# Hand-synchronised two-phase kernel: gated latent cross-attention pipelined with MX weight quantisation, then an MX-quantised gated FFN

A Trainium2 kernel in raw Bass, reviewed for correctness before it was run.

## The reference

~~~python
import numpy as np
import jax
import jax.numpy as jnp
def _softmax(x, axis=-1):
    return jax.nn.softmax(x, axis=axis)
def _gelu(x):
    return jax.nn.gelu(x, approximate=True)
def _silu(x):
    return jax.nn.silu(x)
def _sigmoid(x):
    return jax.nn.sigmoid(x)
def _layernorm(x, axis=-1, eps=1e-05):
    m = jnp.mean(x, axis=axis, keepdims=True)
    v = jnp.var(x, axis=axis, keepdims=True)
    return (x - m) / jnp.sqrt(v + eps)
def _scatter_add(tgt, idx, src, axis=0):
    return tgt.at[idx].add(src)
def _segment_sum(src, seg, n):
    return jax.ops.segment_sum(src, seg, n)
kernel_name = 'mk_flamingo_gated_d1_seqx_r8_c8734d'
def setup_inputs(seed: int=0):
    np.random.seed(seed)
    _w = jnp.asarray
    def _rec_inputs():
        import jax
        import jax.numpy as jnp
        _rk = jax.random.key(seed)
        x = -0.000125 + 0.9999 * jax.random.normal(jax.random.fold_in(_rk, 1), (16, 128, 256), jnp.float32)
        _lenS = 128 - jax.random.randint(jax.random.fold_in(_rk, 7), (16,), 0, max(1, 128 // 4) + 1, jnp.int32)
        _lenS2 = 128 - jax.random.randint(jax.random.fold_in(_rk, 8), (16,), 0, max(1, 128 // 4) + 1, jnp.int32)
        _ctx_2048P = jax.random.normal(jax.random.fold_in(_rk, 11), (16, 16, 256), jnp.float32)
        _ctx_2048c = jax.random.dirichlet(jax.random.fold_in(_rk, 511), 0.3 * jnp.ones((16,), jnp.float32), (16, 128))
        _ctx_2048t = jnp.einsum('bsk,bkd->bsd', _ctx_2048c, _ctx_2048P)
        _ctx_2048t = _ctx_2048t * jax.lax.rsqrt(jnp.mean(jnp.square(_ctx_2048t)) + 1e-12) * 0.953939
        ctx_2048 = -1.52775e-05 + 0.999936 * (_ctx_2048t + 0.3 * jax.random.normal(jax.random.fold_in(_rk, 611), (16, 128, 256), jnp.float32))
        _g = jax.random.normal(jax.random.fold_in(_rk, 9001), (2, 1), jnp.float32)
        _g = jnp.sign(_g) * jnp.maximum(jnp.abs(_g), 1.0) + (_g == 0) * 1.0
        g_xattn = _g[0]
        g_ffn = _g[1]
        return (x, ctx_2048, g_xattn, g_ffn)
    x, ctx_2048, g_xattn, g_ffn = _rec_inputs()
    def _L0_xattn_setup():
        import jax, jax.numpy as jnp
        import numpy as np
        B, DIM1, DIM2, LATENT, T = (16, 128, 128, 64, 256)
        LN_EPS = 1e-05
        key = jax.random.key(seed)
        ks = jax.random.split(key, 8)
        def xavier(k, shape):
            fan_out, fan_in = shape
            std = float(np.sqrt(2.0 / (fan_in + fan_out)))
            return jax.random.normal(k, shape, dtype=jnp.float32) * std
        return {'input1': jax.random.normal(ks[0], (B, DIM1, T), dtype=jnp.float32), 'input2': jax.random.normal(ks[1], (B, DIM2, T), dtype=jnp.float32), 'theta_w': xavier(ks[2], (LATENT, DIM2)), 'theta_b': jnp.zeros((LATENT,), jnp.float32), 'phi_w': xavier(ks[3], (LATENT, DIM1)), 'phi_b': jnp.zeros((LATENT,), jnp.float32), 'g_w': xavier(ks[4], (LATENT, DIM1)), 'g_b': jnp.zeros((LATENT,), jnp.float32), 'ln_gamma': jnp.ones((LATENT, T), jnp.float32), 'ln_beta': jnp.zeros((LATENT, T), jnp.float32), 'out_w': xavier(ks[5], (DIM2, LATENT)), 'out_b': jnp.zeros((DIM2,), jnp.float32)}
    _L0_xattn_all = _L0_xattn_setup()
    _L0_xattn_in = {k: v for k, v in _L0_xattn_all.items() if k in ('theta_w', 'theta_b', 'phi_w', 'phi_b', 'g_w', 'g_b', 'ln_gamma', 'ln_beta', 'out_w', 'out_b')}
    del _L0_xattn_all
    def _L0_ffn_setup():
        import jax, jax.numpy as jnp
        import numpy as np
        BLOCK = 32
        SCALE_EMAX = 127.0
        def _quantize_elem(x, ebits, mfrac, max_norm):
            ax = jnp.abs(x)
            priv = jnp.floor(jnp.log2(jnp.where(ax == 0, 1.0, ax)))
            min_exp = float(-2 ** (ebits - 1) + 2)
            priv = jnp.maximum(priv, min_exp)
            scale = jnp.exp2(priv - mfrac)
            q = jnp.round(x / scale) * scale
            return jnp.clip(q, -max_norm, max_norm)
        def _quantize_mx(x, ebits, mfrac, emax_elem, max_norm):
            shp = x.shape
            xb = x.reshape(shp[:-1] + (shp[-1] // BLOCK, BLOCK))
            amax = jnp.max(jnp.abs(xb), axis=-1, keepdims=True)
            sexp = jnp.floor(jnp.log2(jnp.where(amax == 0, 1.0, amax))) - emax_elem
            sexp = jnp.clip(sexp, -SCALE_EMAX, SCALE_EMAX)
            scale = jnp.exp2(sexp)
            q = _quantize_elem(xb / scale, ebits, mfrac, max_norm) * scale
            return q.reshape(shp)
        def _q_act(x):
            return _quantize_mx(x, 2, 3.0, 2.0, 7.5)
        def _q_w(w):
            return _quantize_mx(w, 2, 1.0, 2.0, 6.0)
        def _mx_linear(x, w):
            return jnp.einsum('bsh,oh->bso', _q_act(x), _q_w(w))
        key = jax.random.key(seed)
        k1, k2, k3, k4 = jax.random.split(key, 4)
        B, S, H, I = (1, 512, 256, 1024)
        x = jax.random.normal(k1, (B, S, H), dtype=jnp.float32)
        w_gate = jax.random.normal(k2, (I, H), dtype=jnp.float32) * 0.02
        w_up = jax.random.normal(k3, (I, H), dtype=jnp.float32) * 0.02
        w_down = jax.random.normal(k4, (H, I), dtype=jnp.float32) * 0.02
        return {'x': x, 'w_gate': w_gate, 'w_up': w_up, 'w_down': w_down}
    _L0_ffn_all = _L0_ffn_setup()
    _L0_ffn_in = {k: v for k, v in _L0_ffn_all.items() if k in ('w_gate', 'w_up', 'w_down')}
    del _L0_ffn_all
    return {'x': x, 'ctx_2048': ctx_2048, 'g_xattn': g_xattn, 'g_ffn': g_ffn, 'L0_xattn_theta_w': _L0_xattn_in['theta_w'], 'L0_xattn_theta_b': _L0_xattn_in['theta_b'], 'L0_xattn_phi_w': _L0_xattn_in['phi_w'], 'L0_xattn_phi_b': _L0_xattn_in['phi_b'], 'L0_xattn_g_w': _L0_xattn_in['g_w'], 'L0_xattn_g_b': _L0_xattn_in['g_b'], 'L0_xattn_ln_gamma': _L0_xattn_in['ln_gamma'], 'L0_xattn_ln_beta': _L0_xattn_in['ln_beta'], 'L0_xattn_out_w': _L0_xattn_in['out_w'], 'L0_xattn_out_b': _L0_xattn_in['out_b'], 'L0_ffn_w_gate': _L0_ffn_in['w_gate'], 'L0_ffn_w_up': _L0_ffn_in['w_up'], 'L0_ffn_w_down': _L0_ffn_in['w_down']}
def reference(x, ctx_2048, g_xattn, g_ffn, L0_xattn_theta_w, L0_xattn_theta_b, L0_xattn_phi_w, L0_xattn_phi_b, L0_xattn_g_w, L0_xattn_g_b, L0_xattn_ln_gamma, L0_xattn_ln_beta, L0_xattn_out_w, L0_xattn_out_b, L0_ffn_w_gate, L0_ffn_w_up, L0_ffn_w_down):
    import jax
    import jax.numpy as jnp
    def _L0_xattn_ref(input1, input2, theta_w, theta_b, phi_w, phi_b, g_w, g_b, ln_gamma, ln_beta, out_w, out_b):
        import jax, jax.numpy as jnp
        import numpy as np
        B, DIM1, DIM2, LATENT, T = (16, 128, 128, 64, 256)
        LN_EPS = 1e-05
        theta_x = jnp.einsum('ld,bdt->btl', theta_w, input2) + theta_b
        phi_x = jnp.einsum('ld,bdt->blt', phi_w, input1) + phi_b[:, None]
        scores = jnp.einsum('btl,bls->bts', theta_x, phi_x)
        p = jax.nn.softmax(scores, axis=-1)
        g_x = jnp.einsum('ld,bdt->btl', g_w, input1) + g_b
        t_x = jnp.einsum('bts,bsl->blt', p, g_x)
        mu = jnp.mean(t_x, axis=(1, 2), keepdims=True)
        var = jnp.var(t_x, axis=(1, 2), keepdims=True)
        h = (t_x - mu) * jax.lax.rsqrt(var + LN_EPS) * ln_gamma + ln_beta
        h = jax.nn.relu(h)
        w_t = jnp.einsum('ol,blt->bot', out_w, h) + out_b[None, :, None]
        return w_t + input2
    def _L0_ffn_ref(x, w_gate, w_up, w_down):
        import jax, jax.numpy as jnp
        import numpy as np
        BLOCK = 32
        SCALE_EMAX = 127.0
        def _quantize_elem(x, ebits, mfrac, max_norm):
            ax = jnp.abs(x)
            priv = jnp.floor(jnp.log2(jnp.where(ax == 0, 1.0, ax)))
            min_exp = float(-2 ** (ebits - 1) + 2)
            priv = jnp.maximum(priv, min_exp)
            scale = jnp.exp2(priv - mfrac)
            q = jnp.round(x / scale) * scale
            return jnp.clip(q, -max_norm, max_norm)
        def _quantize_mx(x, ebits, mfrac, emax_elem, max_norm):
            shp = x.shape
            xb = x.reshape(shp[:-1] + (shp[-1] // BLOCK, BLOCK))
            amax = jnp.max(jnp.abs(xb), axis=-1, keepdims=True)
            sexp = jnp.floor(jnp.log2(jnp.where(amax == 0, 1.0, amax))) - emax_elem
            sexp = jnp.clip(sexp, -SCALE_EMAX, SCALE_EMAX)
            scale = jnp.exp2(sexp)
            q = _quantize_elem(xb / scale, ebits, mfrac, max_norm) * scale
            return q.reshape(shp)
        def _q_act(x):
            return _quantize_mx(x, 2, 3.0, 2.0, 7.5)
        def _q_w(w):
            return _quantize_mx(w, 2, 1.0, 2.0, 6.0)
        def _mx_linear(x, w):
            return jnp.einsum('bsh,oh->bso', _q_act(x), _q_w(w))
        gate = _mx_linear(x, w_gate)
        up = _mx_linear(x, w_up)
        inter = jax.nn.silu(gate) * up
        return _mx_linear(inter, w_down)
    x = x + jnp.tanh(g_xattn[0]) * _L0_xattn_ref(_layernorm(x, axis=-1), ctx_2048, L0_xattn_theta_w, L0_xattn_theta_b, L0_xattn_phi_w, L0_xattn_phi_b, L0_xattn_g_w, L0_xattn_g_b, L0_xattn_ln_gamma, L0_xattn_ln_beta, L0_xattn_out_w, L0_xattn_out_b)
    x = x + jnp.tanh(g_ffn[0]) * _L0_ffn_ref(_layernorm(x, axis=-1), L0_ffn_w_gate, L0_ffn_w_up, L0_ffn_w_down)
    return x
_drawn_inputs = setup_inputs
def setup_inputs(seed=0):
    import zlib
    import numpy as np
    out = dict(_drawn_inputs(seed))
    spreads = {'L0_xattn_theta_b': (0.0, 0.1),
     'L0_xattn_phi_b': (0.0, 0.1),
     'L0_xattn_g_b': (0.0, 0.1),
     'L0_xattn_ln_gamma': (1.0, 0.2),
     'L0_xattn_ln_beta': (0.0, 0.1),
     'L0_xattn_out_b': (0.0, 0.1)}
    factors = {}
    for name, (base, spread) in spreads.items():
        noise = np.random.default_rng([zlib.crc32(name.encode()), seed]).standard_normal(out[name].shape)
        drawn = base * np.exp(spread * noise) if base else spread * noise
        out[name] = jnp.asarray(drawn.astype(out[name].dtype))
    for name, factor in factors.items():
        out[name] = (out[name] * factor).astype(out[name].dtype)
    return out
~~~

## The kernel

A first version; none has passed the check yet.

The kernel runs the whole gated block over eight pairs of batches on all five engines, in rolled loops with peeled ends and explicit semaphores. Phase A normalises x, does the latent cross-attention and joint layer norm, leaves the residual in `x2`, and meanwhile quantises and transposes one chunk of FFN weights per step into `wT`. Phase B normalises `x2`, quantises activations by an fp8 cast at a chosen scale, and runs gate, up and down in bf16, where the quantised values are exact. PSUM banks are shared between uses, and `wait_ge` values computed from the pair index guard each reuse.

~~~python
import concourse.bass as bass
from concourse import mybir
from contextlib import ExitStack
def gated_cross_attention_mx_ffn(nc, x, ctx_in, g_xattn, g_ffn, theta_w, theta_b, phi_w, phi_b, g_w, g_b,
                                 ln_gamma, ln_beta, out_w, out_b, w_gate, w_up, w_down, y):
    F32, BF16, I32, FP8 = mybir.dt.float32, mybir.dt.bfloat16, mybir.dt.int32, mybir.dt.float8e4
    ALU, ACT, AX = mybir.AluOpType, mybir.ActivationFunctionType, mybir.AxisListType
    B, D, T = x.shape
    L = theta_w.shape[0]
    I = w_gate.shape[0]
    P = 128
    assert D == P and 2 * L == P and B % 2 == 0 and T == 2 * P
    PAIRS = B // 2
    HT = T // P
    EPS = 1e-5
    MXB = 32
    NB = T // MXB
    GRP = I // T
    CH = I // P
    assert CH == PAIRS
    EXPONENT = 0x7F800000
    TINY = 2.0 ** -120
    stack = ExitStack()
    with stack:
        def sb(name, shape, dt=F32):
            return stack.enter_context(nc.sbuf_tensor(name, shape, dt))
        def sem(name):
            return stack.enter_context(nc.semaphore(name))
        nat_tp = sb("nat_tp", [P, D])
        nat_g = sb("nat_g", [L, D])
        nat_ow = sb("nat_ow", [P, 2, L])
        bias_theta = sb("bias_theta", [P, 1])
        bias_phi = sb("bias_phi", [P, 1])
        bias_g = sb("bias_g", [P, L])
        bias_out = sb("bias_out", [P, 1])
        gamma = sb("gamma", [P, T])
        beta = sb("beta", [P, T])
        gates = sb("gates", [P, 2])
        tanh_g = sb("tanh_g", [P, 2])
        ident = sb("ident", [P, P])
        ident16 = sb("ident16", [P, P], BF16)
        avg = sb("avg", [P, P])
        neg_half = sb("neg_half", [P, B])
        eps = sb("eps", [P, B])
        projT = sb("projT", [P, 5 * L])
        thetaT, phiT, gT = projT[:, 0:L], projT[:, L:2 * L], projT[:, 2 * L:3 * L]
        outT = projT[:, 3 * L:5 * L]
        xin = [sb(f"xin{s}", [P, 2, T]) for s in range(2)]
        cin = [sb(f"cin{s}", [P, 2, T]) for s in range(2)]
        st1 = sb("st1", [P, 2, 6])
        mv1 = [sb(f"mv1_{s}", [P, 2, 2]) for s in range(2)]
        ve1 = [sb(f"ve1_{s}", [P, 2]) for s in range(2)]
        rstd1 = [sb(f"rstd1_{s}", [P, 2]) for s in range(2)]
        xn1 = [sb(f"xn1_{s}", [P, 2, T]) for s in range(2)]
        thph = sb("thph", [P, 2, T])
        gx = [sb(f"gx{s}", [P, 2, HT, L]) for s in range(2)]
        nmax = [sb(f"nmax{s}", [P, 2 * HT]) for s in range(2)]
        rsum = [sb(f"rsum{s}", [P, 2 * HT]) for s in range(2)]
        rinv = sb("rinv", [P, 2 * HT])
        prob = [sb(f"prob{s}", [P, 2, HT, T]) for s in range(2)]
        probT = sb("probT", [P, 2, HT, T])
        st2 = sb("st2", [P, 6])
        mv2 = sb("mv2", [P, 2])
        lat_stat = sb("lat_stat", [P, 2])
        mom = [sb(f"mom{s}", [P, 2]) for s in range(2)]
        negvar = sb("negvar", [P, 1])
        ve2 = sb("ve2", [P, 1])
        rstd2 = sb("rstd2", [P, 1])
        lna = sb("lna", [P, T])
        lnb = sb("lnb", [P, T])
        hlat = sb("hlat", [P, T])
        gctx = sb("gctx", [P, 2, T])
        x2 = sb("x2", [P, B, T])
        st3 = sb("st3", [P, 2, 6])
        mv3_pair = sb("mv3_pair", [P, 2, 2])
        mv3 = sb("mv3", [P, B, 2])
        ve3 = sb("ve3", [P, B])
        rstd3 = sb("rstd3", [P, B])
        wraw = [sb(f"wraw{s}", [P, 3, T]) for s in range(2)]
        wamax = sb("wamax", [P, 3 * NB])
        wpow = sb("wpow", [P, 3 * NB])
        wscale = sb("wscale", [P, 3 * NB])
        wscale16 = [sb(f"wscale16_{s}", [P, 3 * NB], BF16) for s in range(3)]
        wrecip = [sb(f"wrecip{s}", [P, 3 * NB]) for s in range(2)]
        wy = [sb(f"wy{s}", [P, 3 * T]) for s in range(2)]
        wmagic = [sb(f"wmagic{s}", [P, 3 * T]) for s in range(2)]
        wt = sb("wt", [P, 3 * T])
        wq = [sb(f"wq{s}", [P, 3 * T]) for s in range(2)]
        wclip = sb("wclip", [P, 3, MXB, NB], BF16)
        wqb = sb("wqb", [P, 3, MXB, NB], BF16)
        wT = sb("wT", [P, 6, CH, P], BF16)
        xn3 = sb("xn3", [P, 2, T])
        amax = sb("amax", [P, 2 * I // MXB])
        apow = sb("apow", [P, 2 * I // MXB])
        ascale = sb("ascale", [P, 2 * I // MXB])
        ascale16 = sb("ascale16", [P, 2 * I // MXB], BF16)
        arecip = sb("arecip", [P, 2 * I // MXB])
        q8 = sb("q8", [P, 2 * I], FP8)
        qclip = sb("qclip", [P, 2 * I], BF16)
        xqb = sb("xqb", [P, 2, HT, P], BF16)
        xqT = [sb(f"xqT{s}", [P, 2, HT, P], BF16) for s in range(2)]
        silu = [sb(f"silu{s}", [P, I]) for s in range(2)]
        inter = sb("inter", [P, 2, I])
        iqb = sb("iqb", [P, 2, CH, P], BF16)
        iqT = [sb(f"iqT{s}", [P, CH, P], BF16) for s in range(2)]
        yout = [sb(f"yout{s}", [P, 2, T]) for s in range(2)]
        ps = stack.enter_context(nc.psum_tensor("ps", [P, 8, 512], F32))
        ps_thph = ps[:, 0, :].rearrange("p (a t) -> p a t", a=2)
        ps_g = ps[:, 7, 0:T]
        ps_tx = ps[:, 6, 0:T]
        ps_sc = ps[:, 2:4, :].rearrange("p b (a s) -> p b a s", a=HT)
        ps_pT = ps[:, 4:6, :].rearrange("p b (a t) -> p b a t", a=HT)
        ps_out = ps[:, 4:6, 0:T]
        ps_mom = ps[:, 7, T:T + 2]
        ps_wT16 = [ps[:, 4 + m // 3, 320:512].bitcast(BF16)[:, (m % 3) * P:(m % 3 + 1) * P] for m in range(6)]
        ps_wT_all = ps[:, 4:6, 320:512].bitcast(BF16)
        ps_projT = ps[:, 4, 0:5 * L]
        ps_gate = ps[:, 0:2, :].rearrange("p b n -> p (b n)")
        ps_up = ps[:, 2:4, :].rearrange("p b n -> p (b n)")
        ps_iT = [ps[:, 4 + t, :].bitcast(BF16).rearrange("p (c n) -> p c n", n=P) for t in range(2)]
        ps_xT = ps[:, 6, 0:T].bitcast(BF16).rearrange("p (c n) -> p c n", n=P)
        ps_dn = ps[:, 7, :].rearrange("p (t h) -> p t h", t=2)
        proj_in, param_in, gate_in = sem("proj_in"), sem("param_in"), sem("gate_in")
        x_in = [sem(f"x_in{s}") for s in range(2)]
        c_in = [sem(f"c_in{s}") for s in range(2)]
        w_in = [sem(f"w_in{s}") for s in range(2)]
        y_out = [sem(f"y_out{s}") for s in range(2)]
        zeroed, ident_ok, const_ok, projT_mm, projT_ok, tanh_ok = (
            sem("zeroed"), sem("ident_ok"), sem("const_ok"), sem("projT_mm"), sem("projT_ok"), sem("tanh_ok"))
        zeroed_avg, avg_ok = sem("zeroed_avg"), sem("avg_ok")
        N_PARAM = 10
        ln1_bn, ln1_mv, ln1_ve, ln1_rstd, xn1_ok = sem("ln1_bn"), sem("ln1_mv"), sem("ln1_ve"), sem("ln1_rstd"), sem("xn1_ok")
        theta_mm, phi_mm, g_mm, thph_ok, g_ok = sem("theta_mm"), sem("phi_mm"), sem("g_mm"), sem("thph_ok"), sem("g_ok")
        score_mm, max_ok, exp_ok, rinv_ok, norm_ok = sem("score_mm"), sem("max_ok"), sem("exp_ok"), sem("rinv_ok"), sem("norm_ok")
        probT_mm, probT_ok, pv_mm = sem("probT_mm"), sem("probT_ok"), sem("pv_mm")
        tx_bn, tx_mv, tx_stat, mom_mm, mom_ok, negvar_ok = (
            sem("tx_bn"), sem("tx_mv"), sem("tx_stat"), sem("mom_mm"), sem("mom_ok"), sem("negvar_ok"))
        tx_ve, tx_rstd, lna_ok, lnb_ok, hlat_ok, out_mm = (
            sem("tx_ve"), sem("tx_rstd"), sem("lna_ok"), sem("lnb_ok"), sem("hlat_ok"), sem("out_mm"))
        gctx_ok, x2pre_ok, x2_ok, ln3_bn, ln3_mv = sem("gctx_ok"), sem("x2pre_ok"), sem("x2_ok"), sem("ln3_bn"), sem("ln3_mv")
        w_amax, w_pow, w_scale, w_recip, w_y, w_exp, w_magic = (
            sem("w_amax"), sem("w_pow"), sem("w_scale"), sem("w_recip"), sem("w_y"), sem("w_exp"), sem("w_magic"))
        w_t, w_q, w_clip, w_qb, wT_mm, wT_ok = sem("w_t"), sem("w_q"), sem("w_clip"), sem("w_qb"), sem("wT_mm"), sem("wT_ok")
        ln3_aggr = sem("ln3_aggr")
        ln3_ve, ln3_rstd = sem("ln3_ve"), sem("ln3_rstd")
        xn3_ok, xa_amax, xa_pow, xa_scale, xa_recip, xa_q8, xa_clip, xq_ok = (
            sem("xn3_ok"), sem("xa_amax"), sem("xa_pow"), sem("xa_scale"), sem("xa_recip"), sem("xa_q8"), sem("xa_clip"), sem("xq_ok"))
        xqT_mm, xqT_ok = sem("xqT_mm"), sem("xqT_ok")
        gate_mm, up_mm, silu_ok, inter_ok = sem("gate_mm"), sem("up_mm"), sem("silu_ok"), sem("inter_ok")
        ia_amax, ia_pow, ia_scale, ia_recip, ia_q8, ia_clip, iq_ok = (
            sem("ia_amax"), sem("ia_pow"), sem("ia_scale"), sem("ia_recip"), sem("ia_q8"), sem("ia_clip"), sem("iq_ok"))
        iqT_mm, iqT_ok = sem("iqT_mm"), sem("iqT_ok")
        down_mm, y_ok = sem("down_mm"), sem("y_ok")
        class Pair:
            def __init__(self, j, s):
                self.j, self.s, self.k = j, s, 2 * j + s
            def shift(self, n):
                q = self.s + n
                return Pair(self.j + q // 2, q % 2)
            def exists(self):
                return not isinstance(self.k, int) or 0 <= self.k < PAIRS
            def later_than(self, n):
                return not isinstance(self.k, int) or self.k > n
            def up_to(self, n):
                return min(self.k + n + 1, PAIRS) if isinstance(self.k, int) else self.k + n + 1
            def at(self, n, size):
                return slice(n, n + size) if isinstance(n, int) else bass.ds(n, size)
            def one(self):
                return self.at(self.k, 1)
            def half(self):
                return self.at(self.j, 1)
            def batches(self):
                return self.at(2 * self.k, 2)
            def batch(self, b):
                return self.at(2 * self.k + b, 1)
        def each_step(eng, body, last, first_loop, loops):
            for n in range(first_loop):
                body(Pair(n // 2, n % 2))
            first = Pair(first_loop // 2, first_loop % 2)
            with eng.Fori(first.j, first.j + loops) as j:
                body(Pair(j, first.s))
                body(Pair(j, first.s).shift(1))
            for n in range(first_loop + 2 * loops, last + 1):
                body(Pair(n // 2, n % 2))
        A_STEPS = dict(last=PAIRS + 1, first_loop=2, loops=(PAIRS - 3) // 2)
        B_STEPS = dict(last=PAIRS, first_loop=1, loops=(PAIRS - 2) // 2)
        block = stack.enter_context(nc.Block())
        @block.sync
        def _(sp):
            for dst, src in ((nat_tp[0:L, :], theta_w), (nat_tp[L:P, :], phi_w), (nat_g[:], g_w),
                             (nat_ow[:, 0, :], out_w), (nat_ow[:, 1, :], out_w)):
                sp.dma_start(dst, src).then_inc(proj_in, 16)
            def load(q):
                if not q.exists():
                    return
                if q.later_than(1):
                    sp.wait_ge(xn1_ok, q.k - 1)
                    sp.wait_ge(x2pre_ok, q.k - 1)
                    sp.wait_ge(theta_mm, q.k - 1)
                sp.dma_start(xin[q.s][:], x[q.batches()].rearrange("b d t -> d b t")).then_inc(x_in[q.s], 16)
                sp.dma_start(cin[q.s][:], ctx_in[q.batches()].rearrange("b d t -> d b t")).then_inc(c_in[q.s], 16)
                if q.later_than(1):
                    sp.wait_ge(w_y, q.k - 1)
                for n, w in enumerate((w_gate, w_up)):
                    sp.dma_start(wraw[q.s][:, n, :],
                                 w.rearrange("(c p) h -> p c h", p=P)[:, q.one(), :]).then_inc(w_in[q.s], 16)
                sp.dma_start(wraw[q.s][:, 2, :],
                             w_down[q.s * P:(q.s + 1) * P, :].rearrange("p (c f) -> p c f", f=T)[:, q.half(), :])\
                  .then_inc(w_in[q.s], 16)
            each_step(sp, load, last=PAIRS - 1, first_loop=2, loops=(PAIRS - 2) // 2)
            def store(q):
                sp.wait_ge(y_ok, q.k + 1)
                sp.dma_start(y[q.batches()].rearrange("b d t -> d b t"), yout[q.s][:]).then_inc(y_out[q.s], 16)
            each_step(sp, store, last=PAIRS - 1, first_loop=0, loops=PAIRS // 2)
            for s in range(2):
                sp.wait_ge(y_out[s], 16 * (PAIRS // 2))
        @block.gpsimd
        def _(pool):
            g = nc.gpsimd
            g.memset(ident[:], 0.0).then_inc(zeroed, 1)
            g.memset(ident16[:], 0.0).then_inc(zeroed, 1)
            pool.wait_ge(zeroed, 2)
            for m in (ident, ident16):
                g.affine_select(out=m[:], in_=m[:], compare_op=ALU.not_equal, fill=1.0, base=0,
                                pattern=[[-1, P]], channel_multiplier=1).then_inc(ident_ok, 1)
            g.memset(neg_half[:], -0.5).then_inc(const_ok, 1)
            g.memset(eps[:], EPS).then_inc(const_ok, 1)
            pool.wait_ge(const_ok, 2)
            def rstd_x(q):
                pool.wait_ge(ln1_mv, q.k + 1)
                g.tensor_tensor(ve1[q.s][:], mv1[q.s][:, :, 1], eps[:, 0:2], ALU.add).then_inc(ln1_ve, 1)
                pool.wait_ge(ln1_ve, q.k + 1)
                g.tensor_tensor(rstd1[q.s][:], ve1[q.s][:], neg_half[:, 0:2], ALU.pow).then_inc(ln1_rstd, 1)
            def rstd_latent(q):
                pool.wait_ge(negvar_ok, q.k + 1)
                g.tensor_tensor(ve2[:], eps[:, 0:1], negvar[:], ALU.subtract).then_inc(tx_ve, 1)
                pool.wait_ge(tx_ve, q.k + 1)
                g.tensor_tensor(rstd2[:], ve2[:], neg_half[:, 0:1], ALU.pow).then_inc(tx_rstd, 1)
            def gated_residual(q):
                g.tensor_scalar(gctx[:], cin[q.s][:], bias_out[:], tanh_g[:, 0:1], ALU.add, ALU.mult).then_inc(gctx_ok, 1)
                pool.wait_ge(gctx_ok, q.k + 1)
                g.tensor_tensor(x2[:, q.batches(), :], gctx[:], xin[q.s][:], ALU.add).then_inc(x2pre_ok, 1)
            def scale_weights(q):
                pool.wait_ge(w_recip, q.k + 1)
                if q.later_than(1):
                    pool.wait_ge(w_magic, q.k - 1)
                g.tensor_tensor(wy[q.s][:].rearrange("p (n w) -> p n w", w=MXB),
                                wraw[q.s][:].rearrange("p m (n w) -> p (m n) w", w=MXB),
                                wrecip[q.s][:].unsqueeze(2).broadcast_to([P, 3 * NB, MXB]), ALU.mult).then_inc(w_y, 1)
            def round_weights(q):
                pool.wait_ge(w_magic, q.k + 1)
                g.tensor_tensor(wt[:], wy[q.s][:], wmagic[q.s][:], ALU.add).then_inc(w_t, 1)
                pool.wait_ge(w_t, q.k + 1)
                if q.later_than(1):
                    pool.wait_ge(w_clip, q.k - 1)
                g.tensor_tensor(wq[q.s][:], wt[:], wmagic[q.s][:], ALU.subtract).then_inc(w_q, 1)
            def step(q):
                if q.exists():
                    pool.wait_ge(c_in[q.s], 16 * (q.j + 1))
                    pool.wait_ge(x_in[q.s], 16 * (q.j + 1))
                if q.shift(-2).exists():
                    rstd_latent(q.shift(-2))
                if q.exists():
                    gated_residual(q)
                if q.shift(1).exists():
                    rstd_x(q.shift(1))
                if q.shift(-1).exists():
                    round_weights(q.shift(-1))
                if q.exists():
                    scale_weights(q)
            rstd_x(Pair(0, 0))
            pool.wait_ge(param_in, 16 * N_PARAM)
            pool.wait_ge(tanh_ok, 1)
            each_step(pool, step, **A_STEPS)
            pool.wait_ge(ln3_mv, PAIRS)
            g.tensor_tensor(ve3[:], mv3[:, :, 1], eps[:], ALU.add).then_inc(ln3_ve, 1)
            pool.wait_ge(ln3_ve, 1)
            g.tensor_tensor(rstd3[:], ve3[:], neg_half[:], ALU.pow).then_inc(ln3_rstd, 1)
        @block.scalar
        def _(act):
            s = nc.scalar
            for n, gate in enumerate((g_xattn, g_ffn)):
                act.dma_start(gates[:, n:n + 1], gate.partition_broadcast(P)).then_inc(gate_in, 16)
            for h in range(2):
                half = slice(h * L, (h + 1) * L)
                act.dma_start(bias_theta[half, :], theta_b.unsqueeze(1)).then_inc(param_in, 16)
                act.dma_start(bias_phi[half, :], phi_b.unsqueeze(1)).then_inc(param_in, 16)
                act.dma_start(gamma[half, :], ln_gamma).then_inc(param_in, 16)
                act.dma_start(beta[half, :], ln_beta).then_inc(param_in, 16)
            act.dma_start(bias_g[:], g_b.partition_broadcast(P)).then_inc(param_in, 16)
            act.dma_start(bias_out[:], out_b.unsqueeze(1)).then_inc(param_in, 16)
            act.wait_ge(projT_mm, 1)
            s.activation(projT[:], ps_projT, ACT.Copy).then_inc(projT_ok, 1)
            act.wait_ge(gate_in, 32)
            s.activation(tanh_g[:], gates[:], ACT.Tanh).then_inc(tanh_ok, 1)
            act.wait_ge(param_in, 16 * N_PARAM)
            def probT_out(q):
                act.wait_ge(probT_mm, q.k + 1)
                if q.later_than(0):
                    act.wait_ge(pv_mm, q.k)
                s.activation(probT[:], ps_pT, ACT.Copy).then_inc(probT_ok, 1)
            def theta_phi_out(q):
                act.wait_ge(phi_mm, q.k + 1)
                if q.later_than(0):
                    act.wait_ge(score_mm, q.k)
                s.activation(thph[:, 0, :], ps_thph[:, 0, :], ACT.Identity, bias=bias_theta[:])
                s.activation(thph[:, 1, :], ps_thph[:, 1, :], ACT.Identity, bias=bias_phi[:]).then_inc(thph_ok, 1)
            def latent_relu(q):
                act.wait_ge(lnb_ok, q.k + 1)
                if q.later_than(0):
                    act.wait_ge(out_mm, q.k)
                s.activation(hlat[:], lnb[:], ACT.Relu).then_inc(hlat_ok, 1)
            def weights_out(q):
                act.wait_ge(wT_mm, q.k + 1)
                s.activation(wT[:, :, q.one(), :].rearrange("p (b r) c n -> p b r (c n)", b=2),
                             ps_wT_all.rearrange("p b (r n) -> p b r n", n=P), ACT.Copy).then_inc(wT_ok, 1)
            def exps(q):
                act.wait_ge(max_ok, q.k + 1)
                if q.later_than(1):
                    act.wait_ge(probT_mm, q.k - 1)
                for b in range(2):
                    for t in range(HT):
                        c = b * HT + t
                        last = s.activation(prob[q.s][:, b, t, :], ps_sc[:, b, t, :], ACT.Exp, bias=nmax[q.s][:, c:c + 1],
                                            accum_out=rsum[q.s][:, c:c + 1])
                last.then_inc(exp_ok, 1)
            def step_a(q):
                if q.shift(-1).exists():
                    probT_out(q.shift(-1))
                if q.exists():
                    theta_phi_out(q)
                if q.shift(-2).exists():
                    latent_relu(q.shift(-2))
                    weights_out(q.shift(-2))
                if q.exists():
                    exps(q)
            each_step(act, step_a, **A_STEPS)
            def silu_out(q, t):
                act.wait_ge(gate_mm, 2 * q.k + t + 1)
                if q.later_than(0):
                    act.wait_ge(inter_ok, 2 * q.k + t - 1)
                s.activation(silu[t][:], ps_gate, ACT.Silu).then_inc(silu_ok, 1)
            def inner_out(q, t):
                act.wait_ge(iqT_mm, 2 * q.k + t + 1)
                if q.later_than(0):
                    act.wait_ge(down_mm, q.k)
                s.activation(iqT[t][:], ps_iT[t], ACT.Copy).then_inc(iqT_ok, 1)
            def tokens_out(q):
                act.wait_ge(xqT_mm, q.k + 1)
                if q.later_than(1):
                    act.wait_ge(up_mm, 2 * q.k - 2)
                s.activation(xqT[q.s][:].rearrange("p t h n -> p (t h) n"), ps_xT, ACT.Copy).then_inc(xqT_ok, 1)
            def step_b(q):
                if q.exists():
                    silu_out(q, 0)
                if q.shift(-1).exists():
                    inner_out(q.shift(-1), 0)
                    inner_out(q.shift(-1), 1)
                if q.exists():
                    silu_out(q, 1)
                if q.shift(1).exists():
                    tokens_out(q.shift(1))
            tokens_out(Pair(0, 0))
            each_step(act, step_b, **B_STEPS)
        @block.vector
        def _(dve):
            v = nc.vector
            v.memset(avg[:], 0.0).then_inc(zeroed_avg, 1)
            dve.wait_ge(zeroed_avg, 1)
            v.memset(avg[0:L, 0:L], 1.0 / L)
            v.memset(avg[L:P, L:P], 1.0 / L).then_inc(avg_ok, 1)
            def stats_x(q, magic):
                if q.exists():
                    dve.wait_ge(x_in[q.s], 16 * (q.j + 1))
                    for b in range(2):
                        last = v.bn_stats(st1[:, b, :], xin[q.s][:, b, :])
                    last.then_inc(ln1_bn, 1)
                    dve.wait_ge(ln1_bn, q.k + 1)
                if magic.exists():
                    weight_exponent(magic)
                if q.exists():
                    for b in range(2):
                        last = v.bn_aggr(mv1[q.s][:, b, :], st1[:, b, :])
                    last.then_inc(ln1_mv, 1)
            def apply_x(q):
                dve.wait_ge(ln1_rstd, q.k + 1)
                if q.later_than(1):
                    dve.wait_ge(g_mm, q.k - 1)
                for b in range(2):
                    last = v.tensor_scalar(xn1[q.s][:, b, :], xin[q.s][:, b, :], mv1[q.s][:, b, 0:1],
                                           rstd1[q.s][:, b:b + 1], ALU.subtract, ALU.mult)
                last.then_inc(xn1_ok, 1)
            def g_out(q):
                dve.wait_ge(g_mm, q.k + 1)
                if q.later_than(1):
                    dve.wait_ge(pv_mm, q.k - 1)
                v.tensor_tensor(gx[q.s][:].rearrange("p b h l -> p (b h) l"), ps_g.rearrange("p (n l) -> p n l", l=L),
                                bias_g[:].unsqueeze(1).broadcast_to([P, 2 * HT, L]), ALU.add).then_inc(g_ok, 1)
            def row_max(q):
                dve.wait_ge(score_mm, q.k + 1)
                v.tensor_reduce(nmax[q.s][:], ps_sc.rearrange("p b a s -> p (b a) s"), AX.X, ALU.max,
                                negate=True).then_inc(max_ok, 1)
            def normalise(q):
                dve.wait_ge(exp_ok, q.k + 1)
                v.reciprocal(rinv[:], rsum[q.s][:]).then_inc(rinv_ok, 1)
                dve.wait_ge(rinv_ok, q.k + 1)
                for b in range(2):
                    for t in range(HT):
                        c = b * HT + t
                        last = v.tensor_scalar(prob[q.s][:, b, t, :], prob[q.s][:, b, t, :], rinv[:, c:c + 1], None,
                                               ALU.mult)
                last.then_inc(norm_ok, 1)
            def latent_moments(q):
                dve.wait_ge(mom_mm, q.k + 1)
                v.tensor_copy(mom[q.s][:], ps_mom).then_inc(mom_ok, 1)
                dve.wait_ge(mom_ok, q.k + 1)
                m = mom[q.s]
                v.tensor_scalar(negvar[:], m[:, 0:1], m[:, 0:1], m[:, 1:2], ALU.mult, ALU.subtract).then_inc(negvar_ok, 1)
            def latent_norm(q):
                v.scalar_tensor_tensor(lna[:], ps_tx, mom[q.s][:, 0:1], gamma[:], ALU.subtract, ALU.mult).then_inc(lna_ok, 1)
                dve.wait_ge(lna_ok, q.k + 1)
                dve.wait_ge(tx_rstd, q.k + 1)
                if q.later_than(0):
                    dve.wait_ge(hlat_ok, q.k)
                v.scalar_tensor_tensor(lnb[:], lna[:], rstd2[:], beta[:], ALU.mult, ALU.add).then_inc(lnb_ok, 1)
            def stats_and_scales(r, w, l):
                if r.exists():
                    dve.wait_ge(out_mm, r.k + 1)
                    dve.wait_ge(x2pre_ok, r.k + 1)
                    pair = x2[:, r.batches(), :]
                    v.scalar_tensor_tensor(pair, ps_out, tanh_g[:, 0:1], pair, ALU.mult, ALU.add).then_inc(x2_ok, 1)
                    dve.wait_ge(x2_ok, r.k + 1)
                if w.exists():
                    dve.wait_ge(w_in[w.s], 48 * (w.j + 1))
                    v.tensor_reduce(wamax[:], wraw[w.s][:].rearrange("p m (n w) -> p (m n) w", w=MXB), AX.X, ALU.max,
                                    apply_absolute_value=True).then_inc(w_amax, 1)
                if r.exists():
                    for b in range(2):
                        last = v.bn_stats(st3[:, b, :], x2[:, r.batch(b), :].rearrange("p b t -> p (b t)"))
                    last.then_inc(ln3_bn, 1)
                    dve.wait_ge(ln3_bn, r.k + 1)
                if w.exists():
                    dve.wait_ge(w_amax, w.k + 1)
                    v.tensor_scalar(wpow[:].bitcast(I32), wamax[:].bitcast(I32), EXPONENT, None, ALU.bitwise_and)\
                     .then_inc(w_pow, 1)
                if r.exists():
                    for b in range(2):
                        last = v.bn_aggr(mv3_pair[:, b, :], st3[:, b, :])
                    last.then_inc(ln3_aggr, 1)
                if w.exists():
                    dve.wait_ge(w_pow, w.k + 1)
                    v.tensor_scalar(wscale[:], wpow[:], TINY, 0.25, ALU.max, ALU.mult).then_inc(w_scale, 1)
                if r.exists():
                    dve.wait_ge(ln3_aggr, r.k + 1)
                    v.tensor_copy(mv3[:, r.batches(), :], mv3_pair[:]).then_inc(ln3_mv, 1)
                if w.exists():
                    dve.wait_ge(w_scale, w.k + 1)
                    if w.later_than(1):
                        dve.wait_ge(w_y, w.k - 1)
                    v.reciprocal(wrecip[w.s][:], wscale[:]).then_inc(w_recip, 1)
                if l.exists():
                    dve.wait_ge(pv_mm, l.k + 1)
                    v.bn_stats(st2[:], ps_tx).then_inc(tx_bn, 1)
                    dve.wait_ge(tx_bn, l.k + 1)
                if w.exists():
                    v.tensor_scalar(wscale16[w.s][:], wpow[:], TINY, 0.25, ALU.max, ALU.mult)
                if l.exists():
                    v.bn_aggr(mv2[:], st2[:]).then_inc(tx_mv, 1)
                    dve.wait_ge(tx_mv, l.k + 1)
                    v.tensor_copy(lat_stat[:, 0:1], mv2[:, 0:1])
                    v.scalar_tensor_tensor(lat_stat[:, 1:2], mv2[:, 0:1], mv2[:, 0:1], mv2[:, 1:2], ALU.mult, ALU.add)\
                     .then_inc(tx_stat, 1)
            def weight_exponent(q):
                dve.wait_ge(w_y, q.k + 1)
                if q.later_than(1):
                    dve.wait_ge(w_q, q.k - 1)
                v.tensor_scalar(wmagic[q.s][:].bitcast(I32), wy[q.s][:].bitcast(I32), EXPONENT, None, ALU.bitwise_and)\
                 .then_inc(w_exp, 1)
            def weight_magic(q):
                m = wmagic[q.s][:]
                dve.wait_ge(w_exp, q.k + 1)
                v.tensor_scalar(m, m, 1.0, 1.5 * 2.0 ** 22, ALU.max, ALU.mult).then_inc(w_magic, 1)
            def weight_finish(q):
                dve.wait_ge(w_q, q.k + 1)
                v.tensor_scalar(wclip[:].rearrange("p m w n -> p m n w"),
                                wq[q.s][:].rearrange("p (m n w) -> p m n w", m=3, w=MXB), 6.0, -6.0,
                                ALU.min, ALU.max).then_inc(w_clip, 1)
                dve.wait_ge(w_clip, q.k + 1)
                if q.later_than(0):
                    dve.wait_ge(wT_mm, q.k)
                v.tensor_tensor(wqb[:], wclip[:],
                                wscale16[q.s][:].rearrange("p (m n) -> p m n", m=3).unsqueeze(2)
                                .broadcast_to([P, 3, MXB, NB]), ALU.mult).then_inc(w_qb, 1)
            def step_a(q):
                if q.shift(-2).exists():
                    latent_moments(q.shift(-2))
                if q.shift(-1).exists():
                    normalise(q.shift(-1))
                if q.exists():
                    apply_x(q)
                if q.shift(-2).exists():
                    weight_finish(q.shift(-2))
                    latent_norm(q.shift(-2))
                if q.exists():
                    g_out(q)
                stats_x(q.shift(1), q.shift(-1))
                if q.shift(-1).exists():
                    weight_magic(q.shift(-1))
                if q.exists():
                    row_max(q)
                stats_and_scales(q.shift(-2), q, q.shift(-1))
            stats_x(Pair(0, 0), Pair(0, 0).shift(-1))
            dve.wait_ge(param_in, 16 * N_PARAM)
            each_step(dve, step_a, **A_STEPS)
            def quantise(q, src, groups, dst, s_amax, s_pow, s_scale, s_recip, s_q8, s_clip, s_done):
                n = groups * T
                nb = n // MXB
                v.tensor_reduce(amax[:, 0:nb], src.rearrange("p (n w) -> p n w", w=MXB), AX.X, ALU.max,
                                apply_absolute_value=True).then_inc(s_amax, 1)
                halves = [slice(t * nb // 2, (t + 1) * nb // 2) for t in range(2)]
                dve.wait_ge(s_amax, q.k + 1)
                v.tensor_scalar(apow[:, 0:nb].bitcast(I32), amax[:, 0:nb].bitcast(I32), EXPONENT, None,
                                ALU.bitwise_and).then_inc(s_pow, 1)
                dve.wait_ge(s_pow, q.k + 1)
                v.tensor_scalar(ascale[:, 0:nb], apow[:, 0:nb], TINY, 16.0, ALU.max, ALU.mult).then_inc(s_scale, 1)
                dve.wait_ge(s_scale, q.k + 1)
                v.reciprocal(arecip[:, 0:nb], ascale[:, 0:nb]).then_inc(s_recip, 1)
                dve.wait_ge(s_recip, q.k + 1)
                v.tensor_scalar(ascale16[:, halves[0]], apow[:, halves[0]], TINY, 16.0, ALU.max, ALU.mult)
                v.tensor_tensor(q8[:, 0:n].rearrange("p (n w) -> p n w", w=MXB), src.rearrange("p (n w) -> p n w", w=MXB),
                                arecip[:, 0:nb].unsqueeze(2).broadcast_to([P, nb, MXB]), ALU.mult,
                                saturate=False).then_inc(s_q8, 1)
                dve.wait_ge(s_q8, q.k + 1)
                v.tensor_scalar(ascale16[:, halves[1]], apow[:, halves[1]], TINY, 16.0, ALU.max, ALU.mult)
                v.tensor_scalar(qclip[:, 0:n].rearrange("p (g w n) -> p g n w", g=groups, w=MXB),
                                q8[:, 0:n].rearrange("p (g n w) -> p g n w", g=groups, w=MXB), 7.5 / 64, -7.5 / 64,
                                ALU.min, ALU.max).then_inc(s_clip, 1)
                dve.wait_ge(s_clip, q.k + 1)
                if q.later_than(0):
                    dve.wait_ge(*s_done[1])
                v.tensor_tensor(dst.rearrange("p (g w n) -> p g w n", g=groups, w=MXB),
                                qclip[:, 0:n].rearrange("p (g w n) -> p g w n", g=groups, w=MXB),
                                ascale16[:, 0:nb].rearrange("p (g n) -> p g n", g=groups).unsqueeze(2)
                                .broadcast_to([P, groups, MXB, NB]), ALU.mult).then_inc(s_done[0], 1)
            def tokens(q):
                for b in range(2):
                    last = v.tensor_scalar(xn3[:, b, :], x2[:, q.batch(b), :].rearrange("p b t -> p (b t)"),
                                           mv3[:, q.batch(b), 0], rstd3[:, q.batch(b)], ALU.subtract, ALU.mult)
                last.then_inc(xn3_ok, 1)
                dve.wait_ge(xn3_ok, q.k + 1)
                quantise(q, xn3[:].rearrange("p b t -> p (b t)"), 2, xqb[:].rearrange("p b h n -> p (b h n)"),
                         xa_amax, xa_pow, xa_scale, xa_recip, xa_q8, xa_clip, (xq_ok, (xqT_mm, q.k)))
            def inner(q, t):
                dve.wait_ge(silu_ok, 2 * q.k + t + 1)
                dve.wait_ge(up_mm, 2 * q.k + t + 1)
                v.tensor_tensor(inter[:, t, :], silu[t][:], ps_up, ALU.mult).then_inc(inter_ok, 1)
            def inner_quantise(q):
                dve.wait_ge(inter_ok, 2 * q.k + 2)
                quantise(q, inter[:].rearrange("p t i -> p (t i)"), 2 * GRP, iqb[:].rearrange("p t c n -> p (t c n)"),
                         ia_amax, ia_pow, ia_scale, ia_recip, ia_q8, ia_clip, (iq_ok, (iqT_mm, 2 * q.k)))
            def final(q):
                dve.wait_ge(down_mm, q.k + 1)
                if q.later_than(1):
                    dve.wait_ge(y_out[q.s], 16 * q.j)
                v.scalar_tensor_tensor(yout[q.s][:], ps_dn, tanh_g[:, 1:2], x2[:, q.batches(), :], ALU.mult, ALU.add)\
                 .then_inc(y_ok, 1)
            def step_b(q):
                if q.shift(-1).exists():
                    inner_quantise(q.shift(-1))
                if q.exists():
                    inner(q, 0)
                if q.shift(1).exists():
                    tokens(q.shift(1))
                if q.exists():
                    inner(q, 1)
                if q.shift(-1).exists():
                    final(q.shift(-1))
            dve.wait_ge(ln3_rstd, 1)
            tokens(Pair(0, 0))
            each_step(dve, step_b, **B_STEPS)
        @block.tensor
        def _(pe):
            t_ = nc.tensor
            pe.wait_ge(ident_ok, 2)
            pe.wait_ge(proj_in, 16 * 5)
            t_.transpose(ps_projT[:, 0:2 * L], nat_tp[:], ident[:])
            t_.transpose(ps_projT[:, 2 * L:3 * L], nat_g[:], ident[0:L, 0:L])
            t_.transpose(ps_projT[:, 3 * L:5 * L], nat_ow[:].rearrange("p a l -> p (a l)"), ident[:]).then_inc(projT_mm, 1)
            pe.wait_ge(projT_ok, 1)
            pe.wait_ge(avg_ok, 1)
            half = [slice(0, L), slice(L, P)]
            def theta(q):
                pe.wait_ge(c_in[q.s], 16 * (q.j + 1))
                if q.later_than(0):
                    pe.wait_ge(thph_ok, q.k)
                for b in range(2):
                    last = t_.matmul(ps_thph[half[b], 0, :], thetaT, cin[q.s][:, b, :], start=True, stop=True)
                last.then_inc(theta_mm, 1)
            def phi_g(q):
                pe.wait_ge(xn1_ok, q.k + 1)
                for b in range(2):
                    last = t_.matmul(ps_thph[half[b], 1, :], phiT, xn1[q.s][:, b, :], start=True, stop=True)
                last.then_inc(phi_mm, 1)
                if q.later_than(1):
                    pe.wait_ge(mom_ok, q.k - 1)
                elif q.later_than(0):
                    pe.wait_ge(g_ok, q.k)
                for b in range(2):
                    for h in range(HT):
                        n = b * HT + h
                        last = t_.matmul(ps_g[:, n * L:(n + 1) * L], xn1[q.s][:, b, h * P:(h + 1) * P], gT,
                                         start=True, stop=True)
                last.then_inc(g_mm, 1)
            def scores(q):
                pe.wait_ge(thph_ok, q.k + 1)
                if q.later_than(0):
                    pe.wait_ge(exp_ok, q.k)
                for t in range(HT):
                    for b in range(2):
                        last = t_.matmul(ps_sc[:, b, t, :], thph[half[b], 0, t * P:(t + 1) * P], thph[half[b], 1, :],
                                         start=True, stop=True)
                last.then_inc(score_mm, 1)
            def prob_transpose(q):
                pe.wait_ge(norm_ok, q.k + 1)
                if q.later_than(1):
                    pe.wait_ge(x2_ok, q.k - 1)
                elif q.later_than(0):
                    pe.wait_ge(probT_ok, q.k)
                for b in range(2):
                    for t in range(HT):
                        for h in range(HT):
                            last = t_.transpose(ps_pT[:, b, h, t * P:(t + 1) * P], prob[q.s][:, b, t, h * P:(h + 1) * P],
                                                ident[:])
                last.then_inc(probT_mm, 1)
            def values(q):
                pe.wait_ge(probT_ok, q.k + 1)
                pe.wait_ge(g_ok, q.k + 1)
                if q.later_than(0):
                    pe.wait_ge(lna_ok, q.k)
                for b in range(2):
                    for h in range(HT):
                        last = t_.matmul(ps_tx[half[b], :], gx[q.s][:, b, h, :], probT[:, b, h, :],
                                         start=(h == 0), stop=(h == HT - 1))
                last.then_inc(pv_mm, 1)
            def moments(q):
                pe.wait_ge(tx_stat, q.k + 1)
                pe.wait_ge(g_ok, q.up_to(1))
                t_.matmul(ps_mom, avg[:], lat_stat[:], start=True, stop=True).then_inc(mom_mm, 1)
            def out_proj(q):
                pe.wait_ge(hlat_ok, q.k + 1)
                pe.wait_ge(wT_ok, q.k + 1)
                for b in range(2):
                    last = t_.matmul(ps_out[:, b, :], outT[half[b], :], hlat[half[b], :], start=True, stop=True)
                last.then_inc(out_mm, 1)
            def weights_transpose(q):
                pe.wait_ge(w_qb, q.k + 1)
                pe.wait_ge(probT_ok, q.up_to(1))
                for m in range(3):
                    for h in range(2):
                        src = wqb[:, m, h * MXB // 2:(h + 1) * MXB // 2, :].rearrange("p w n -> p (w n)")
                        last = t_.transpose(ps_wT16[2 * m + h], src, ident16[:])
                last.then_inc(wT_mm, 1)
            def step_a(q):
                if q.shift(-1).exists():
                    prob_transpose(q.shift(-1))
                if q.exists():
                    theta(q)
                    phi_g(q)
                if q.shift(-2).exists():
                    weights_transpose(q.shift(-2))
                if q.exists():
                    scores(q)
                if q.shift(-1).exists():
                    values(q.shift(-1))
                if q.shift(-2).exists():
                    out_proj(q.shift(-2))
                if q.shift(-1).exists():
                    moments(q.shift(-1))
            each_step(pe, step_a, **A_STEPS)
            def tokens_transpose(q):
                pe.wait_ge(xq_ok, q.k + 1)
                if q.later_than(0):
                    pe.wait_ge(xqT_ok, q.k)
                for b in range(2):
                    for h in range(HT):
                        last = t_.transpose(ps_xT[:, b * HT + h, :], xqb[:, b, h, :], ident16[:])
                last.then_inc(xqT_mm, 1)
            def project(q, t, row, dst, done):
                for n in range(2):
                    for h in range(HT):
                        last = t_.matmul(dst[:, n * 512:(n + 1) * 512], xqT[q.s][:, t, h, :],
                                         wT[:, row + h, n * 4:(n + 1) * 4, :], start=(h == 0), stop=(h == HT - 1))
                last.then_inc(done, 1)
            def gate_up(q, t):
                pe.wait_ge(xqT_ok, q.k + 1)
                if t or q.later_than(0):
                    pe.wait_ge(silu_ok, 2 * q.k + t)
                project(q, t, 0, ps_gate, gate_mm)
                if t or q.later_than(0):
                    pe.wait_ge(inter_ok, 2 * q.k + t)
                project(q, t, 2, ps_up, up_mm)
            def inner_transpose(q, t):
                pe.wait_ge(iq_ok, q.k + 1)
                if q.later_than(0):
                    pe.wait_ge(iqT_ok, 2 * q.k)
                for c in range(CH):
                    last = t_.transpose(ps_iT[t][:, c, :], iqb[:, t, c, :], ident16[:])
                last.then_inc(iqT_mm, 1)
            def down(q):
                if q.later_than(0):
                    pe.wait_ge(y_ok, q.k)
                for t in range(2):
                    pe.wait_ge(iqT_ok, 2 * q.k + t + 1)
                    for c in range(CH):
                        g, h = c // 2, c % 2
                        last = t_.matmul(ps_dn[:, t, :], iqT[t][:, c, :], wT[:, 4 + h, 2 * g:2 * g + 2, :],
                                         start=(c == 0), stop=(c == CH - 1))
                last.then_inc(down_mm, 1)
            def step_b(q):
                if q.exists():
                    gate_up(q, 0)
                if q.shift(-1).exists():
                    inner_transpose(q.shift(-1), 0)
                    inner_transpose(q.shift(-1), 1)
                    down(q.shift(-1))
                if q.exists():
                    gate_up(q, 1)
                if q.shift(1).exists():
                    tokens_transpose(q.shift(1))
            pe.wait_ge(x2_ok, PAIRS)
            pe.wait_ge(wT_ok, CH)
            tokens_transpose(Pair(0, 0))
            each_step(pe, step_b, **B_STEPS)
_INS = ["x", "ctx_2048", "g_xattn", "g_ffn", "L0_xattn_theta_w", "L0_xattn_theta_b", "L0_xattn_phi_w", "L0_xattn_phi_b",
        "L0_xattn_g_w", "L0_xattn_g_b", "L0_xattn_ln_gamma", "L0_xattn_ln_beta", "L0_xattn_out_w", "L0_xattn_out_b",
        "L0_ffn_w_gate", "L0_ffn_w_up", "L0_ffn_w_down"]
def kernel(**inputs):
    import numpy as _np
    import concourse.bacc as _bacc
    from concourse import mybir as _mybir
    from concourse.bass_utils import run_bass_kernel_spmd as _run
    nc = _bacc.Bacc("TRN2", target_bir_lowering=False, num_devices=1)
    arrays, args = {}, []
    for name in _INS:
        a = _np.ascontiguousarray(inputs[name])
        arrays[f"in_{name}_dram"] = a
        args.append(nc.dram_tensor(f"in_{name}_dram", a.shape, _mybir.dt.from_np(a.dtype), kind="ExternalInput").ap())
    out = nc.dram_tensor("out_0_dram", inputs["x"].shape, _mybir.dt.float32, kind="ExternalOutput").ap()
    gated_cross_attention_mx_ffn(nc, *args, out)
    r = _run(nc, [arrays], core_ids=[0])
    return r.results[0]["out_0_dram"]
~~~

## The check

The check is the build for the chip, then a run in the instruction-level simulator with its race detector on. The run must end, and the outputs must be finite and agree with the reference within bounds. The ways it can end:

A. it passes
B. a data race: two accesses to the same memory (SBUF, PSUM or DRAM) that nothing orders, a PSUM bank conflict among them
C. a semaphore race: a wait that different increments can meet, or an increment or clear that is not ordered with a wait and can change what the wait sees
D. deadlock or hang: instructions wait on each other for ever, whether the build finds the cycle, the simulator stops, or the run times out
E. NaN or inf turns up in an output or on the way
F. wrong values: finite, but they differ from the reference by more than the check allows
G. a read of memory that was never written or still holds another tile's data, or an access out of bounds
H. the build refuses the kernel: no space, an operand or instruction that the hardware rules do not allow, or a check of the builder such as low-precision accumulation
I. the chip stops the program with an error

## The review, before the run

**Loop coverage.** `A_STEPS` peels n=0,1, loops j=1,2 (n=2..5), then peels 6..9. `B_STEPS` peels 0, loops 1..6, then peels 7,8. Inside the loops every shifted pair lies in 0..7, so a symbolic `exists()` returning True is right. Symbolic `later_than` only turns absent waits into waits on 0; no wait value goes negative.

One substitution loses a real wait. At n=2, `prob_transpose` for k=1 waits `x2_ok` >= 0 instead of `probT_ok` >= 1. PE already waited `probT_ok` >= 1 in `values(0)` at step 1, so this is closed.

**PSUM banks 4/5 (most shared).**
- `weights_transpose(n-2)` waits `probT_ok` >= n, so ACT has drained `ps_pT`.
- `out_proj` waits `wT_ok`, so ACT has drained `ps_wT`.
- The next `prob_transpose` waits `x2_ok` >= k-1, so DVE has drained `ps_out`.
- Step 9 has no `prob_transpose`. There `w_qb` >= 8 comes from DVE after its step-8 `x2_ok`, which covers it.

**Other banks.**
- Bank 7: `moments(n-1)` waits `g_ok` >= n+1; `phi_g(n+1)` waits `mom_ok` >= n. At step 8 `tx_stat` >= 8 follows the copy of pair 6.
- Bank 6: `values` waits `lna_ok`.
- Banks 2/3: `scores` waits `exp_ok`, which itself follows `max_ok`.
- The two row tiles of `scores` and `out_proj` write different banks.
- Phase B starts after `x2_ok` >= 8 and `wT_ok` >= 8, which covers every earlier reader. Inside it, `silu_ok`, `inter_ok`, `iqT_ok`, `xqT_ok` and `y_ok` guard each rewrite.
- Accumulation groups in `values`, `project` and `down` close before another `start=True` hits the same bank and quadrants.

**SBUF reuse.**
- `xin`/`cin` wait for `xn1_ok`, `x2pre_ok` and `theta_mm`; `wraw` waits for `w_y`.
- `wy`, `wmagic`, `wq` and `wrecip` each wait for index k-2.
- `silu[t]` waits `inter_ok` >= 2k+t-1, exactly the count after `inner(k-1,t)`. `xqT` waits `up_mm` >= 2k-2.
- `yout` waits `y_out` >= 16j.
- `wscale16` uses two of its three slots. `weight_finish(n-2)` reads before step n overwrites, and DVE's wait on `lna_ok` in `latent_norm(n-2)`, which covers that read, comes between the two, so two suffice.
- `negvar`, `rstd2` and `lat_stat` are ordered through `tx_rstd`, `negvar_ok` and `mom_mm`.

**Same-engine hazards.** DVE and Pool read-after-write pairs have their own semaphore wait, or a later wait that covers them (`wscale16`, the `ascale16` halves).

**Semaphores.** `proj_in` 80, `param_in` 160, `gate_in` 32 and `w_in` 48 per trip are full totals. A slot's next DMA starts only after all earlier waiters have passed.

**Deadlock.** Walking step n over PE, ACT, DVE and Pool, each wait points to an earlier step, to an earlier item of step n or to a DMA of SP. SP's `load(n+1)` needs only pair n-1 and older.

**Layouts.** Gate, up and activations share the (w, n) contraction order, split at w=16. For down, chunk k=2g+s gives output half s and input group g, matching `2*g:2*g+2`. The attention transposes and the block-diagonal `avg` are right.

**Numerics.** With `16.0`, the fp8 input is y/64. Steps of 2^-9 below 2^-5 equal 1/8, then 1/4 and 1/2, and the clip is 7.5/64. The weight magic 1.5·2^22·2^priv has ulp 2^(priv-1), which is one mantissa bit. Exponential arguments are at most 0, and the variance has eps added.

**Space.** SBUF is about 140 KiB per partition; the Trainium skill's SBUF page gives about 208 KiB usable. There are about 95 semaphores. Pool never touches PSUM, and bf16 reaches PSUM only by PE transposes.

**Least trust.** In the phase B loop, `mv3[:, q.batch(b), 0]` and `rstd3[:, q.batch(b)]` are scalar pointers at register-held offsets. Phase A instead goes through `mv3_pair`. The weight DMAs pair `[P, T]` with `[P, 1, T]`, and matmuls pair `[P, 512]` with `[P, 4, 128]`. These are builder questions that the code alone does not close.

Chances: A 60, B 7, C 2, D 4, E 2, F 7, G 2, H 15, I 1.

Forecast: A.

## The result

The version passed the check.

## Why

The shown run decides only that this version passed. No earlier try and no run with a guard removed is shown, so every "would break" below is read from the code and not run.

**Peeled and rolled steps agree.** With `PAIRS` = 8, `A_STEPS` rolls n=2..5 and peels 0, 1 and 6..9; `B_STEPS` rolls n=1..6 and peels 0, 7 and 8. In those ranges every shifted pair lies in 0..7, so `not isinstance(self.k, int)` may answer True. One more trip in `A_STEPS` would roll n=7 too. `stats_x` would then take pair 8 and wait for `x_in[0]` >= 80, while four loads give 64: a hang.

**The clamped waits.** `min(self.k + n + 1, PAIRS)` in `up_to` matters at the tail. `moments` for pair 7 waits `g_ok` >= 8, and `weights_transpose` for pair 7 waits `probT_ok` >= 8. Without `min` both would ask for 9, which never comes. In the rolled steps the unclamped form reaches at most 6.

**The weakened wait.** At n=2, `prob_transpose` for pair 1 takes the symbolic branch and waits `x2_ok` >= 0 in place of `probT_ok` >= 1. PE's own order closes it: `values` for pair 0, at n=1, has already passed `pe.wait_ge(probT_ok, q.k + 1)`. Moving `values` alone to a later step would not expose a race but hang: `moments` for pair 0, at n=1, waits for `tx_stat`, which DVE raises only after `pv_mm` from `values`.

**Banks 4 and 5.** In the steps of phase A three kinds of PE output share them in turn, and each writer waits for the last reader.
- `weights_transpose` waits for ACT's copy of `ps_pT`.
- `out_proj` waits `wT_ok`.
- The next `prob_transpose` waits `x2_ok`, which DVE raises after reading `ps_out`.

At n=9 there is no `prob_transpose`; `w_qb` >= 8 stands in, because DVE raises it after its n=8 read of `ps_out`. Disjoint columns alone would not do: the Trainium skill's page on PSUM gives the bank and quadrant as the unit of collision.

**Phase change.** `pe.wait_ge(x2_ok, PAIRS)` and `pe.wait_ge(wT_ok, CH)` come after every phase A reader of PSUM on DVE and ACT. Inside phase B the counts are exact: before `gate_up(q, t)` there were 2k+t earlier uses, and that is what it waits for on `silu_ok` and `inter_ok`.

**DMA counts.** `w_in` gets three DMAs per pair, and DVE waits for the full 48 per use of a slot. The next three follow `w_y`, which comes after that wait. The same holds for `x_in` and `c_in` through `xn1_ok`, `x2pre_ok` and `theta_mm`.

**Quantisation.** The factor `16.0` turns the reference's scaled value v into v/64. There fp8's fixed step of 2^-9 is 1/8 of v up to v=2, then 1/4 and 1/2, which is the reference grid; the clip `7.5 / 64` follows. A different power of two would shift where the subnormal steps begin and change the small values. For weights, `1.5 * 2.0 ** 22` times the leading power gives an ulp of half that power, one fraction bit.

**Contraction order.** Weights and activations are both written as (w, n), so the permutation cancels in the product. Ordering only one side would give finite wrong values.

**Not settled:** how close the outputs are to the bounds, which guards are redundant, and how other shapes behave.

## On a chip

A simulator pass leaves open the timing of about 95 semaphores raised by all engines: the Trainium skill's page on VectorE names a trn2 bug in which dense increments can deadlock another engine, and nothing shown says whether this density reaches it. The results of `ACT.Exp`, `ACT.Silu`, `ACT.Tanh` and Pool's `ALU.pow` on silicon are also open, and a small difference ahead of the quantisers can move a value by a whole step; for these nothing is shown.

## The review in hindsight

The forecast was right. The deciding step was to treat the symbolic pair as a change of meaning: the review set out which n run in the loops, found that `prob_transpose` at n=2 loses its `probT_ok` wait, and closed it with the wait in `values` one step earlier. The same care at step 9 found the substitute order through `w_qb`.

One real gap: it wrote that `moments(n-1)` waits `g_ok` >= n+1 and that `weights_transpose(n-2)` waits `probT_ok` >= n. At n=8 and n=9 those formulas give 9, a count that never arrives. The code is safe only through the `min` in `up_to`, which the review did not quote.

The deadlock paragraph states its walk without showing a chain, so a reader cannot repeat it.

The place given least trust, `mv3[:, q.batch(b), 0]` and `rstd3[:, q.batch(b)]` as scalar pointers at register-held offsets, was rightly left as a builder question; the pass answers it, as it does the differing shapes of the DMA and matmul operands.

## What to carry to other kernels

When a loop body is shared between peeled trips with integer indices and rolled trips with symbolic ones, evaluate each `exists`, `later_than` and clamp at the first and last rolled trip and at the last peeled trip. For a wait that a symbolic branch weakens, look for an earlier wait in the same engine's order that already covers it. For a PSUM bank with several uses in turn, list its readers and check that each new write follows the last of them, the tail steps where one use drops out included.
